# A change to a kernel

A Trainium2 kernel in Tile. Each change is traced through the code before it is run; then its result is given, and at the end why.

## The inputs

From the reference program:

~~~python
kernel_name = 'mk_conv_preact_d2_conv_nhwc768_6fa7ff'
def setup_inputs(seed: int = 0):
    np.random.seed(seed)
    _w = jnp.asarray
    def _rec_inputs():
        import jax
        import jax.numpy as jnp
        _gk = jax.random.key(seed)
        x = -0.0005963 + 1.001 * jax.random.normal(jax.random.fold_in(_gk, 1), (4, 32, 32, 768), jnp.float32)
        return x
    x = _rec_inputs()
    def _L0_conv_setup():
        import jax, jax.numpy as jnp
        import numpy as np
        NUM_HEADS = 12
        def _get_rel_pos(size: int, rel_pos: jnp.ndarray) -> jnp.ndarray:
            coords = jnp.arange(size)[:, None] - jnp.arange(size)[None, :] + (size - 1)
            return rel_pos[coords]
        key = jax.random.key(seed)
        ks = jax.random.split(key, 6)
        C = 768
        hd = C // NUM_HEADS
        H = W = 32
        x = jax.random.normal(ks[0], (4, H, W, C), dtype=jnp.float32)
        Wqkv = jax.random.normal(ks[1], (C, 3 * C), dtype=jnp.float32) * 0.02
        Wproj = jax.random.normal(ks[2], (C, C), dtype=jnp.float32) * 0.02
        bproj = jax.random.normal(ks[3], (C,), dtype=jnp.float32) * 0.02
        rel_pos_h = jax.random.normal(ks[4], (2 * H - 1, hd), dtype=jnp.float32) * 0.02
        rel_pos_w = jax.random.normal(ks[5], (2 * W - 1, hd), dtype=jnp.float32) * 0.02
        return {'x': x, 'Wqkv': Wqkv, 'Wproj': Wproj, 'bproj': bproj, 'rel_pos_h': rel_pos_h, 'rel_pos_w': rel_pos_w}
    _L0_conv_all = _L0_conv_setup()
    _L0_conv_in = {k: v for k, v in _L0_conv_all.items() if k in ('Wqkv', 'Wproj', 'bproj', 'rel_pos_h', 'rel_pos_w', )}
    del _L0_conv_all
    def _L1_conv_setup():
        import jax, jax.numpy as jnp
        import numpy as np
        NUM_HEADS = 12
        def _rel_index(size):
            return jnp.arange(size)[:, None] - jnp.arange(size)[None, :] + (size - 1)
        key = jax.random.key(seed)
        ks = jax.random.split(key, 7)
        B, H, W, C = (192, 14, 14, 768)
        d = C // NUM_HEADS
        L = 2 * 14 - 1
        return {'x': jax.random.normal(ks[0], (B, H, W, C), dtype=jnp.float32), 'qkv_w': jax.random.normal(ks[1], (3 * C, C), dtype=jnp.float32) * 0.02, 'qkv_b': jax.random.normal(ks[2], (3 * C,), dtype=jnp.float32) * 0.02, 'proj_w': jax.random.normal(ks[3], (C, C), dtype=jnp.float32) * 0.02, 'proj_b': jax.random.normal(ks[4], (C,), dtype=jnp.float32) * 0.02, 'rel_pos_h': jax.random.normal(ks[5], (L, d), dtype=jnp.float32) * 0.02, 'rel_pos_w': jax.random.normal(ks[6], (L, d), dtype=jnp.float32) * 0.02}
    _L1_conv_all = _L1_conv_setup()
    _L1_conv_in = {k: v for k, v in _L1_conv_all.items() if k in ('qkv_w', 'qkv_b', 'proj_w', 'proj_b', 'rel_pos_h', 'rel_pos_w', )}
    del _L1_conv_all
    return {
        "x": x,
        "L0_conv_Wqkv": _L0_conv_in["Wqkv"],
        "L0_conv_Wproj": _L0_conv_in["Wproj"],
        "L0_conv_bproj": _L0_conv_in["bproj"],
        "L0_conv_rel_pos_h": _L0_conv_in["rel_pos_h"],
        "L0_conv_rel_pos_w": _L0_conv_in["rel_pos_w"],
        "L1_conv_qkv_w": _L1_conv_in["qkv_w"],
        "L1_conv_qkv_b": _L1_conv_in["qkv_b"],
        "L1_conv_proj_w": _L1_conv_in["proj_w"],
        "L1_conv_proj_b": _L1_conv_in["proj_b"],
        "L1_conv_rel_pos_h": _L1_conv_in["rel_pos_h"],
        "L1_conv_rel_pos_w": _L1_conv_in["rel_pos_w"],
    }
~~~

## The kernel

This version passes the check below.

~~~python
from contextlib import ExitStack
import concourse.bass as bass
import concourse.tile as tile
from concourse import mybir
from concourse._compat import with_exitstack
FP = mybir.dt.float32
AF = mybir.ActivationFunctionType
ALU = mybir.AluOpType
ENGINES = {getattr(mybir.EngineType, e) for e in ("PE", "DVE", "Activation", "Pool", "SP")}
P = 128
B, HW, C = 4, 32, 768
S = HW * HW
NH, D = 12, 64
NC = C // P
NT = S // P
NG, GS = 32, C // 32
EPS = 1e-5
SCALE = D ** -0.5
HALF = 512
LAYERS = 2
NP = NH // 2
FULL = 2 * HW - 1
BIG = 3.0e38
NB = NC // 2
WIDE = HW + 4
ROWS = (slice(0, D), slice(D, P))
UNITS = 35
@with_exitstack
def attention_blocks(ctx: ExitStack, tc: tile.TileContext, a: dict, out: bass.AP):
    nc = tc.nc
    PSUM = bass.MemoryType.PSUM
    const = ctx.enter_context(tc.tile_pool(name="const", bufs=1))
    wpool = ctx.enter_context(tc.tile_pool(name="weights", bufs=1))
    wopool = ctx.enter_context(tc.tile_pool(name="wo", bufs=4))
    upool = ctx.enter_context(tc.tile_pool(name="unit", bufs=UNITS))
    qkpool = ctx.enter_context(tc.tile_pool(name="qk", bufs=2))
    vpool = ctx.enter_context(tc.tile_pool(name="v", bufs=3))
    scpool = ctx.enter_context(tc.tile_pool(name="sc", bufs=6))
    tmppool = ctx.enter_context(tc.tile_pool(name="tmp", bufs=1))
    tbpool = ctx.enter_context(tc.tile_pool(name="tb", bufs=2))
    ptpool = ctx.enter_context(tc.tile_pool(name="pt", bufs=2))
    relpool = ctx.enter_context(tc.tile_pool(name="rel", bufs=3))
    spool = ctx.enter_context(tc.tile_pool(name="sums", bufs=NC // 2))
    small = ctx.enter_context(tc.tile_pool(name="small", bufs=4))
    dram = ctx.enter_context(tc.tile_pool(name="scratch", bufs=1, space=bass.MemoryType.DRAM))
    dram4 = ctx.enter_context(tc.tile_pool(name="scratch4", bufs=5, space=bass.MemoryType.DRAM))
    dram2 = ctx.enter_context(tc.tile_pool(name="scratch2", bufs=2, space=bass.MemoryType.DRAM))
    ps_s = ctx.enter_context(tc.tile_pool(name="ps_s", bufs=2, space=PSUM))
    ps_m = ctx.enter_context(tc.tile_pool(name="ps_m", bufs=2, space=PSUM))
    mid = [dram.tile([C, S], FP, tag=f"mid{b}", name=f"mid{b}") for b in range(B)]
    srcs = [[a["x"][b] for b in range(B)], mid]
    dsts = [mid, [out[b] for b in range(B)]]
    images = [(l, b) for l in range(LAYERS) for b in range(B)]
    NI = len(images)
    NPAIR = NI * NP
    def unit(name):
        return upool.tile([P, HALF], FP, tag="u", name=name)
    xn_of = {im: [[None] * NC, [None] * NC] for im in range(NI)}
    w_of, wv_of, wo_of = {}, {}, {}
    def chunk(rows, c):
        return rows.rearrange("(p c) s -> p c s", c=NC)[:, c, :]
    def load_x(im, c, h):
        l, b = images[im]
        xn_of[im][h][c] = unit(f"xn_{im}_{c}_{h}")
        load_half(xn_of[im][h][c], l, b, c, h)
    def load_half(to, l, b, c, h):
        nc.sync.dma_start(out=to, in_=chunk(srcs[l][b], c)[:, h * HALF : (h + 1) * HALF])
    def weights_of(g, name):
        if (g, name) not in w_of:
            n = NC if name in "ac" else NB
            w_of[g, name] = wpool.tile([P, n, P], FP, tag=f"w{name}", name=f"w{name}_{g}")
        return w_of[g, name]
    def load_w(g, name):
        im, pair = divmod(g, NP)
        src = a[f"wqk{images[im][0]}"][pair, "ac".index(name)]
        nc.sync.dma_start(out=weights_of(g, name), in_=src.rearrange("p (c o) -> p c o", c=NC))
    def load_wv(g):
        im, pair = divmod(g, NP)
        w = wpool.tile([P, NC, 2 * P], FP, tag="wv", name=f"wv_{g}")
        wv_of[g] = w, None
        nc.sync.dma_start(
            out=w, in_=a[f"wv{images[im][0]}"][pair // 2].rearrange("p (c o) -> p c o", c=NC)
        )
    def combine(g, stage):
        wa, wc, t1, t2, t4 = (weights_of(g, name) for name in "ac124")
        sub = lambda to, x, y: nc.gpsimd.tensor_tensor(to, x, y, ALU.subtract)
        if stage == 0:
            sub(t1, wc[:, :NB], wa[:, :NB])
            sub(wc[:, :NB], wc[:, NB:], wc[:, :NB])
        else:
            sub(t2, wc[:, NB:], t1)
            sub(t4, wa[:, NB:], t2)
    def combine_values(g, stage):
        w, t2 = wv_of[g]
        sub = lambda to, x, y: nc.gpsimd.tensor_tensor(to, x, y, ALU.subtract)
        w11, w21 = w[:, :NB, :P], w[:, NB:, :P]
        w12, w22 = w[:, :NB, P:], w[:, NB:, P:]
        if stage == 0:
            sub(w11, w12, w11)
            sub(w12, w22, w12)
        else:
            t2 = wpool.tile([P, NB, P], FP, tag="w2", name=f"wv2_{g}")
            wv_of[g] = w, t2
            sub(t2, w22, w11)
            sub(w21, w21, t2)
    same_group = ptpool.tile([P, 2, 4, NT, 2, HW], FP, tag="pt", name="same_group")
    same_group = same_group.rearrange("p n r k h i -> p (n r k h i)")[:, :P]
    nc.gpsimd.memset(same_group, 1.0)
    for sign, base in ((1, 0), (-1, GS // NC - 1)):
        nc.gpsimd.affine_select(
            out=same_group, in_=same_group, pattern=[[-sign * (GS // NC), NG], [0, GS // NC]],
            compare_op=ALU.is_ge, fill=0.0, base=base, channel_multiplier=sign,
        )
    tabs = []
    for l in range(LAYERS):
        tab = const.tile([P, 2, 2 * HW], FP, tag=f"tab{l}", name=f"tab{l}")
        nc.gpsimd.memset(tab, 0.0)
        for i, ax in enumerate("hw"):
            src = a[f"rel{ax}{l}"]
            n = src.shape[1]
            nc.scalar.dma_start(out=tab[:, i, FULL - n : FULL], in_=src)
            if n < FULL:
                nc.scalar.copy(
                    tab[:, i, : FULL - n],
                    tab[:, i, FULL - n : FULL - n + 1].to_broadcast([P, FULL - n]),
                )
        nc.scalar.mul(tab, tab, 1.0 / SCALE)
        tabs.append(tab.rearrange("p a r -> p (a r)"))
    for c in range(NC):
        for h in range(2):
            load_x(0, c, h)
    for name in "ac":
        load_w(0, name)
    load_wv(0)
    bo = []
    for l in range(LAYERS):
        t = const.tile([P, NC], FP, tag=f"bo{l}", name=f"bo{l}")
        nc.sync.dma_start(out=t, in_=a[f"bo{l}"])
        bo.append(t)
    bqkv = const.tile([P, 3, NP], FP, tag="bqkv", name="bqkv")
    nc.sync.dma_start(out=bqkv, in_=a["bqkv1"].rearrange("p (k n) -> p k n", k=3))
    means = const.tile([P, NI, 2], FP, tag="means", name="means")
    half_stats = {}
    def stats(im, c, i, x):
        if im not in half_stats:
            half_stats[im] = small.tile([P, 2 * NC, 6], FP, tag="st", bufs=2, name=f"st_{im}"), set()
        st, done = half_stats[im]
        nc.vector.bn_stats(st[:, 2 * c + i, :], x)
        done.add((c, i))
        if len(done) == 2 * NC:
            nc.vector.bn_aggr(means[:, im, :], st.rearrange("p n s -> p (n s)"))
    def norm_first():
        for c in range(NC):
            for i in range(2):
                stats(0, c, i, xn_of[0][i][c])
        mean, var = means[:, 0, 0:1], means[:, 0, 1:2]
        work = small.tile([P, NC + 2], FP, tag="nrm", bufs=2, name="nrm_0")
        off, part, inv, shift, root, mid = (work[:, k : k + 1] for k in range(6))
        total = ps_m.tile([P, 2, HALF], FP, tag="m", name="groups_0")[:, :, 0]
        spare = ps_m.tile([P, 2, HALF], FP, tag="m", name="spare_0")
        def busy(x):
            nc.tensor.matmul(spare[:, 0, : x.shape[-1]], lhsT=same_group, rhs=x, start=True, stop=True)
        for c in (NB, NB):
            busy(xn_of[0][1][c])
        nc.tensor.matmul(total[:, 0:1], lhsT=same_group, rhs=mean, start=True, stop=True)
        nc.vector.scalar_tensor_tensor(off, total[:, 0:1], -NC / GS, mean, ALU.mult, ALU.add)
        nc.vector.scalar_tensor_tensor(part, off, off, var, ALU.mult, ALU.add)
        for _ in range(2):
            busy(same_group)
        nc.tensor.matmul(total[:, 1:2], lhsT=same_group, rhs=part, start=True, stop=True)
        for _ in range(4):
            busy(same_group)
        nc.vector.tensor_scalar(mid, total[:, 0:1], NC / GS, None, ALU.mult)
        nc.vector.tensor_scalar(inv, total[:, 1:2], NC / GS, EPS, ALU.mult, ALU.add)
        nc.scalar.activation(root, inv, AF.Sqrt)
        nc.vector.reciprocal(inv, root)
        nc.vector.tensor_scalar(shift, mid, inv, -1.0, ALU.mult, ALU.mult)
        def apply(c, h, scalar):
            x = xn_of[0][h][c]
            if scalar:
                nc.scalar.activation(x, x, AF.Identity, bias=shift, scale=inv)
            else:
                nc.vector.tensor_scalar(x, x, inv, shift, ALU.mult, ALU.add)
        def exponential_table():
            nc.scalar.activation(root, shift, AF.Exp, scale=0.0)
        return apply, exponential_table
    turned = [const.tile([P, HW], FP, tag=f"turned{k}", name=f"turned{k}") for k in range(3)]
    for t in turned:
        nc.gpsimd.memset(t, 0.0)
    def norm(im):
        work = small.tile([P, NC + 2], FP, tag="nrm", bufs=2, name=f"nrm_{im}")
        inv, shift, var = (work[:, k : k + 1] for k in range(3))
        w0, w1, w2 = turned
        n = GS // NC
        by_group = lambda x: x.rearrange("p (g k) -> p g k", k=n)
        def spread(to, x):
            total = work[:, : HW // n]
            nc.vector.tensor_reduce(total, by_group(x), mybir.AxisListType.X, ALU.add)
            nc.vector.tensor_scalar(
                by_group(to), total.unsqueeze(2).to_broadcast([P, HW // n, n]), 1.0 / n, None, ALU.mult
            )
        def group_means():
            nc.vector.tensor_copy(w0[:, :2], means[:, im, :])
            nc.vector.transpose(w1, w0)
            spread(w0, w1)
        def squares():
            nc.gpsimd.tensor_tensor(w1, w1, w0, ALU.subtract)
            nc.gpsimd.tensor_tensor(w1, w1, w1, ALU.mult)
        def group_variances():
            spread(w1, w1)
            nc.vector.transpose(w2, w0)
            nc.vector.transpose(w0, w1)
            nc.vector.tensor_scalar(var, w2[:, 1:2], w0[:, 0:1], EPS, ALU.add, ALU.add)
            nc.scalar.activation(inv, var, AF.Sqrt)
        def inverses():
            nc.vector.reciprocal(inv, inv)
            nc.vector.tensor_scalar(shift, w2[:, 0:1], inv, -1.0, ALU.mult, ALU.mult)
        def apply(c, h):
            x = xn_of[im][h][c]
            nc.scalar.activation(x, x, AF.Identity, bias=shift, scale=inv)
        return {6: group_means, 7: group_variances, 0: inverses}, squares, apply
    sum_tiles = {}
    def sums(im, which, c, engine=nc.gpsimd):
        x0, x1 = xn_of[im]
        if which != 1:
            sum_tiles[im, which, c] = spool.tile(
                [P, HALF], FP, tag=f"s{which}", name=f"s{which}_{im}_{c}"
            )
        s = lambda k: sum_tiles[im, k, c]
        to, x, y = {
            1: lambda: (x1[c], x1[c], x1[c + NB]),
            2: lambda: (s(2), x1[c], x0[c]),
            3: lambda: (s(3), x0[c], x1[c]),
            4: lambda: (s(4), x0[c + NB], s(2)),
        }[which]()
        engine.tensor_tensor(to, x, y, ALU.add if which == 1 else ALU.subtract)
    qk_of, v_of, rel_of, t_of = {}, {}, {}, {}
    class Crossed:
        def __init__(self, make):
            self.make, self.parts = make, None
        def part(self):
            self.parts = self.parts or self.make()
            self.last = next(self.parts, None)
        def between(self, scalar=False):
            x = self.last[:, 0:1]
            if scalar:
                nc.scalar.copy(x, x)
                return
            nc.vector.tensor_reduce(x, x, mybir.AxisListType.X, ALU.max)
    def crossed(t, pairs, two, kept=1):
        n = len(pairs)
        for half in range(2):
            for at in range(n):
                at = n - 1 - at if half else at
                for h in range(2):
                    h = h ^ half
                    to, w, x = two(t, pairs[at], h, ROWS[h ^ half])
                    nc.tensor.matmul(
                        to, lhsT=w, rhs=x, start=at == half == 0, stop=at == 0 and half == 1
                    )
            if half == 0:
                yield two(t, pairs[n - 1], 1, slice(0, P))[kept]
    def products(g, kind):
        im, pair = divmod(g, NP)
        wa, wc, t1, t2, t4 = (weights_of(g, name) for name in "ac124")
        x0, x1 = xn_of[im]
        s2, s3, s4 = ([sum_tiles.get((im, k, c)) for c in range(NB)] for k in (2, 3, 4))
        bias = images[im][0] > 0
        if kind == 0:
            for which, tag in enumerate("qk"):
                qk_of[g, which] = qkpool.tile([P, S], FP, tag=tag, name=f"{tag}_{g}")
        q, k = qk_of[g, 0], qk_of[g, 1]
        t = ps_m.tile([P, 2, HALF], FP, tag="m", name=f"pj_{g}_{kind}")
        ops = {
            0: ((wa, x0), (wa[:, NB:], x0[NB:])),
            1: ((t2, s2), (wc, s3)),
            2: ((t1, x1), (t4, x1[NB:])),
            3: ((wc[:, NB:], s4),),
        }[kind]
        if kind == 3:
            w, x = ops[0]
            for c in range(NB):
                for h, rows in enumerate(ROWS):
                    nc.tensor.matmul(
                        t[:, h, :], lhsT=w[rows, c, :], rhs=x[c][rows, :],
                        start=(c == 0), stop=(c == NB - 1),
                    )
        else:
            yield from crossed(t, range(NB), lambda t, c, h, rows: (
                t[:, h, :], ops[h][0][rows, c, :], ops[h][1][c][rows, :]
            ))
        qs = [q[:, :HALF], q[:, HALF:]]
        ks = [k.rearrange("p (a m) -> p a m", a=4)[:, :, i * P : (i + 1) * P] for i in range(2)]
        ts = [t[:, h, :] for h in range(2)]
        turned = lambda x: x.rearrange("p (m a) -> p a m", a=4)
        kept = qs[1].rearrange("p (a m) -> p a m", a=4)
        def add(to, x, y, which=None):
            if which is None or not bias:
                nc.vector.tensor_tensor(to, x, y, ALU.add)
            else:
                nc.vector.scalar_tensor_tensor(
                    to, x, bqkv[:, which, pair : pair + 1], y, ALU.add, ALU.add
                )
        ts = [turned(x) for x in ts]
        if kind == 0:
            nc.scalar.copy(kept, ts[0])
            add(turned(qs[0]), ts[1], kept, 0)
            early_positions.append(lambda: positions(g, 0))
        elif kind == 1:
            add(ks[0], ts[0], kept)
            add(ks[1], ts[1], ks[0])
        elif kind == 2:
            add(turned(qs[1]), ts[1], ks[1], 0)
            add(ks[0], ts[0], ks[0])
            add(ks[1], ts[0], ks[1], 1)
        else:
            add(ks[0], ts[0], ks[0], 1)
            add(ks[0], ts[1], ks[0])
            if g + 1 < NPAIR:
                later.append(lambda: load_w(g + 1, "c"))
    def values(g, kind):
        im = g // NP
        w, w2 = wv_of[g]
        x0, x1 = xn_of[im]
        s2, s3, s4 = ([sum_tiles.get((im, k, c)) for c in range(NB)] for k in (2, 3, 4))
        if kind in (0, 3):
            v_of[g + kind // 3] = vpool.tile([P, NT, P], FP, tag="v", name=f"v_{g + kind // 3}")
        w11, w21 = w[:, :NB, :P], w[:, NB:, :P]
        w12, w22 = w[:, :NB, P:], w[:, NB:, P:]
        blocks = range(4)
        t = ps_m.tile([P, 2, 4, P], FP, tag="m", name=f"pv_{g}_{kind}")
        if kind == 3:
            for b in blocks:
                for c in range(NB):
                    for h, rows in enumerate(ROWS):
                        nc.tensor.matmul(
                            t[:, h, b, :], lhsT=s4[c][rows, b * P : (b + 1) * P], rhs=w22[rows, c, :],
                            start=(b, c) == (0, 0), stop=(b, c) == (3, NB - 1),
                        )
        else:
            ops = {
                0: ((w11, x0), (w21, x0[NB:])),
                1: ((w2, s2), (w12, s3)),
                2: ((w11, x1), (w21, x1[NB:])),
            }[kind]
            yield from crossed(t, [(b, c) for b in blocks for c in range(NB)], lambda t, bc, h, rows: (
                t[:, h, bc[0], :], ops[h][1][bc[1]][rows, bc[0] * P : (bc[0] + 1) * P],
                ops[h][0][rows, bc[1], :],
            ), 2)
        y00, y10 = v_of[g][:, :4], v_of[g][:, 4:]
        if kind:
            y01, y11 = v_of[g + 1][:, :4], v_of[g + 1][:, 4:]
        ts = [t[:, h] for h in range(2)]
        add = lambda to, x, y: nc.vector.tensor_tensor(to, x, y, ALU.add)
        if kind == 0:
            nc.scalar.copy(y10, ts[0])
            add(y00, ts[1], y10)
        elif kind == 3:
            add(y01, ts[0], y10)
            add(y01, ts[1], y01)
        elif kind == 1:
            add(y11, ts[0], y10)
            add(y01, ts[0], y01)
            add(y11, ts[1], y11)
        else:
            add(y10, ts[1], y11)
            add(y01, ts[0], y01)
            add(y11, ts[0], y11)
            if g + 2 < NPAIR:
                later.append(lambda: load_wv(g + 2))
    def positions(g, i):
        l = images[g // NP][0]
        q = qk_of[g, 0]
        if i == 0:
            t_of[g] = dram2.tile([2 * P, HALF], FP, tag="tdr", name=f"tdr_{g}")
        ps = ps_m.tile([P, 2, 4, P], FP, tag="m", name=f"tp_{g}_{i}")
        for j in range(4):
            for h in range(2):
                rows = slice(h * D, (h + 1) * D)
                at = 4 * i + j
                nc.tensor.matmul(
                    ps[:, h, j, :], lhsT=q[rows, at * P : (at + 1) * P], rhs=tabs[l][rows, :],
                    start=True, stop=True,
                )
        t = tmppool.tile([P, 2 * HW, 2, 4], FP, tag="tmp", name=f"t_{g}_{i}")
        nc.scalar.copy(t, ps[:, :, :, 2 * HW :].rearrange("p h j r -> p r h j"))
        raw = tmppool.tile([P, 2, 4, WIDE], FP, tag="raw", name=f"raw_{g}_{i}")
        first = ps[:, :, 0, 2 * HW - WIDE - 4 * 4 * i : 2 * HW - 4 * 4 * i]
        nc.scalar.copy(
            raw, bass.AP(first.tensor, first.offset, [first.ap[0], first.ap[1], [P - 4, 4], [1, WIDE]])
        )
        return lambda: place_positions(g, i, t, raw)
    def place_positions(g, i, t, raw):
        nc.scalar.dma_start(
            out=t_of[g][i * P : (i + 1) * P, :], in_=t.rearrange("p r h j -> p (r h j)")
        )
        both = relpool.tile([P, 2, 2, 4, HW], FP, tag="rel", name=f"rel_{g}_{i}")
        rel, turned = both[:, 0], both[:, 1].rearrange("p h j r -> p (h j r)")
        rel_of[g, i] = rel, turned
        for y in range(4):
            rows = slice(y * HW, (y + 1) * HW)
            nc.scalar.copy(rel[rows], raw[rows, :, :, WIDE - 1 - HW - y : WIDE - 1 - y])
        later.append(lambda: diagonals(g, i))
    def diagonals(g, i):
        td = t_of[g]
        for y in range(4):
            src = bass.AP(
                td.tensor, td.offset + (i * P + HW * y) * HALF + (HW - 1) * 8,
                [[HALF - 8, HW], [1, 8 * HW]],
            )
            (nc.scalar if y % 2 and not g + i else nc.sync).dma_start(
                out=rel_of[g, i][1][y * HW : (y + 1) * HW], in_=src
            )
    sc_of, st_of, tb_of, pt_of, attn_of = {}, {}, {}, {}, {}
    def biases(g, n):
        (rel, turned), m = rel_of[g, n // 4], n % 4
        turned = turned.rearrange("p (l a h j) -> p h j a l", a=4, h=2, j=4)
        for h in range(2):
            sc = scpool.tile([P, HW, HW], FP, tag="sc", name=f"sc_{g}_{n}_{h}")
            sc_of[g, n, h] = sc
            shape = [P, 4, HW, 8]
            nc.gpsimd.tensor_tensor(
                sc.rearrange("p (a k) (u l) -> p a (k u) l", a=4, l=8),
                rel[:, h, m, :].unsqueeze(1).unsqueeze(3).to_broadcast(shape),
                turned[:, h, m].unsqueeze(2).to_broadcast(shape),
                ALU.add,
            )
    def scores(g, n):
        q, k = qk_of[g, 0], qk_of[g, 1]
        ps = [ps_s.tile([P, S], FP, tag="s", name=f"s_{g}_{n}_{h}") for h in range(2)]
        for i in range(2):
            cols = slice(i * HALF, (i + 1) * HALF)
            for h in range(2):
                rows = slice(h * D, (h + 1) * D)
                nc.tensor.matmul(
                    ps[h][:, cols], lhsT=q[rows, n * P : (n + 1) * P], rhs=k[rows, cols],
                    start=True, stop=True,
                )
        return lambda: exponentials(g, n, ps)
    def exponentials(g, n, ps):
        scale = SCALE if g // NP < B else SCALE * SCALE
        st = small.tile([P, 3, 2], FP, tag="sm", name=f"sm_{g}_{n}")
        st_of[g, n] = st
        for h in range(2):
            sc = sc_of[g, n, h].rearrange("p k j -> p (k j)")
            nc.vector.tensor_tensor_reduce(
                out=sc, in0=ps[h], in1=sc, scale=-scale, scalar=BIG, op0=ALU.add, op1=ALU.min,
                accum_out=st[:, 0, h : h + 1],
            )
            nc.scalar.activation(
                sc, sc, AF.Exp, bias=st[:, 0, h : h + 1], scale=-1.0,
                accum_out=st[:, 1, h : h + 1],
            )
    def divide(g, n):
        st = st_of[g, n]
        last = g + 1 == NPAIR
        nc.vector.reciprocal(st[:, 2, :], st[:, 1, :])
        for h in range(2):
            sc = sc_of[g, n, h].rearrange("p k j -> p (k j)")
            if h == 0 and n in (2, 4) and not last:
                nc.gpsimd.tensor_scalar(sc, sc, st[:, 2, h : h + 1], 1.0, ALU.mult, ALU.mult)
            else:
                nc.scalar.mul(sc, sc, st[:, 2, h : h + 1])
    def turn(g, n):
        tb = tbpool.tile([P, HW, 2, HW], FP, tag="tb", name=f"tb_{g}_{n}")
        for h in range(2):
            nc.vector.transpose(tb[:, :, h, :], sc_of[g, n, h])
        td = dram4.tile([P, S * 2], FP, tag="td", name=f"td_{g}_{n}")
        nc.sync.dma_start(out=td, in_=tb.rearrange("p k h i -> p (k h i)"))
        behind[(2, 1, 1, 0)[n % 4]].append(lambda queue=None: read_back(g, n, td, queue))
    def read_back(g, n, td, queue=None):
        quarter, u = divmod(n, 2)
        if u == 0:
            pt_of[g, quarter] = ptpool.tile(
                [P, 2, 4, NT, 2, HW], FP, tag="pt", name=f"pt_{g}_{quarter}"
            )
        (queue or nc.sync).dma_start(
            out=pt_of[g, quarter][:, u].rearrange("p r k h i -> p r (k h i)"),
            in_=td.rearrange("(r j) (a t) -> (j a) r t", r=4, a=4),
        )
    def weigh(g, quarters):
        if quarters[0] % 2 == 0:
            attn_of.setdefault(g, []).append(unit(f"attn_{g}_{quarters[0] // 2}"))
        n = len(quarters)
        av = ps_m.tile([P, S], FP, tag="m", name=f"av_{g}_{quarters[0]}")[:, : n * 2 * P]
        for at, quarter in enumerate(quarters):
            for k in range(NT):
                for h in range(2):
                    rows = slice(h * D, (h + 1) * D)
                    nc.tensor.matmul(
                        av[rows, at * 2 * P : (at + 1) * 2 * P], lhsT=v_of[g][:, k, rows],
                        rhs=pt_of[g, quarter].rearrange("p n r k h i -> p (n r) k h i")[:, :, k, h, :],
                        start=(k == 0), stop=(k == NT - 1),
                    )
        at = quarters[0] % 2 * 2 * P
        to = attn_of[g][quarters[0] // 2][:, at : at + n * 2 * P]
        im, pair = divmod(g, NP)
        if images[im][0] == 0:
            nc.vector.tensor_copy(to, av)
        else:
            nc.vector.tensor_scalar(to, av, bqkv[:, 2, pair : pair + 1], None, ALU.add)
    CUTS = [0, NC // 2, NC - 1, NC]
    LAST = NI - 1
    tables = {}
    def combined(l, o, stage, held={}):
        if stage == 0:
            tables[l, o] = dram.tile([4, P, NB * P], FP, tag=f"tw{l}_{o}", name=f"tw_{l}_{o}")
            held[l, o] = [unit(f"t{k}_{l}_{o}")[:, : NB * P] for k in range(4)]
            for k, t in enumerate(held[l, o]):
                nc.sync.dma_start(
                    out=t, in_=a[f"wo{l}"][o + k % 2 * NB][:, k // 2 * NB * P : (k // 2 + 1) * NB * P]
                )
            return
        b11, b12, b21, b22 = held[l, o]
        sub = lambda to, x, y: nc.gpsimd.tensor_tensor(to, x, y, ALU.subtract)
        if stage == 1:
            sub(b11, b12, b11)
            sub(b12, b22, b12)
        elif stage == 2:
            sub(b22, b22, b11)
            sub(b21, b21, b22)
        else:
            for k, t in enumerate((b11, b22, b12, b21)):
                nc.sync.dma_start(out=tables[l, o][k], in_=t)
    order = [
        (im, kind, o) for im in range(LAST)
        for kind, o in ("a0", "a1", "a2", "b0", "b1", "b2", "c0", "c1", "d0", "c2", "d1", "d2")
    ]
    order = [(im, kind, int(o)) for im, kind, o in order]
    order_of = {group: at for at, group in enumerate(order)}
    out_weights = {}
    def fetch_out(at):
        if at >= len(order):
            if at < len(order) + 2:
                fetch(3 + 4 * (at - len(order)))
            return
        im, kind, o = order[at]
        l = images[im][0]
        raw = lambda k: a[f"wo{l}"][o + k % 2 * NB][:, k // 2 * NB * P : (k // 2 + 1) * NB * P]
        made = lambda k: tables[l, o][k - 1]
        out_weights[im, kind, o] = []
        for k, src in enumerate({
            "a": lambda: (raw(0), made(3)), "b": lambda: (raw(2), made(2)),
            "c": lambda: (made(1), made(4)), "d": lambda: (raw(3),),
        }[kind]()):
            w = wopool.tile([P, NB, P], FP, tag="wo", name=f"wo_{im}_{kind}{o}_{k}")
            nc.sync.dma_start(out=w, in_=src.rearrange("p (c o) -> p c o", o=P))
            out_weights[im, kind, o].append(w)
    s3_of, kept_x, kept_y = {}, {}, {}
    def out_sums(im, which, c):
        part = lambda k, i: attn_of[im * NP + k * NB + c][i]
        if which == 3:
            s3_of[im, c] = unit(f"os3_{im}_{c}")
        to, x, y, op = {
            3: lambda: (s3_of[im, c], part(0, 0), part(0, 1), ALU.subtract),
            1: lambda: (part(0, 1), part(0, 1), part(1, 1), ALU.add),
            2: lambda: (part(0, 0), part(0, 1), part(0, 0), ALU.subtract),
            4: lambda: (part(1, 0), part(1, 0), part(0, 0), ALU.subtract),
        }[which]()
        nc.gpsimd.tensor_tensor(to, x, y, op)
    def out_product(im, kind, o):
        l = images[im][0]
        ws = out_weights[im, kind, o]
        half = lambda p, i: [attn_of[im * NP + p * NB + c][i] for c in range(NB)]
        t = ps_m.tile([P, 2, HALF], FP, tag="m", name=f"o{kind}_{im}_{o}")
        if kind == "d":
            for c in range(NB):
                for h, rows in enumerate(ROWS):
                    nc.tensor.matmul(
                        t[:, h, :], lhsT=ws[0][rows, c, :], rhs=half(1, 0)[c][rows],
                        start=(c == 0), stop=(c == NB - 1),
                    )
        else:
            xs = {
                "a": lambda: (half(0, 0), [s3_of[im, c] for c in range(NB)]),
                "b": lambda: (half(1, 0), half(0, 0)),
                "c": lambda: (half(0, 1), half(1, 1)),
            }[kind]()
            yield from crossed(t, range(NB), lambda t, c, h, rows: (
                t[:, h, :], ws[h][rows, c, :], xs[h][c][rows]
            ))
        t0, t1 = t[:, 0, :], t[:, 1, :]
        add = lambda to, x, y: nc.vector.tensor_tensor(to, x, y, ALU.add)
        def with_bias(to, x, y, o):
            nc.vector.scalar_tensor_tensor(to, x, bo[l][:, o : o + 1], y, ALU.add, ALU.add)
        if kind == "a":
            kept_x[o], kept_y[o] = unit(f"ox_{im}_{o}"), unit(f"oy_{im}_{o}")
            nc.vector.tensor_copy(kept_x[o], t0)
            add(kept_y[o], t1, kept_x[o])
        elif kind == "b":
            x, y, r = kept_x[o], kept_y[o], unit(f"or_{im}_{o}_0")
            with_bias(r, t0, x, o)
            add(x, t1, x)
            add(y, t1, y)
            complete(im, o, 0, r, 4 if o == 2 else 1)
        elif kind == "c":
            x, y, r = kept_x[o], kept_y[o], unit(f"or_{im}_{o}_1")
            add(x, t0, x)
            with_bias(r, t1, y, o)
            with_bias(y, t0, y, o + NB)
            complete(im, o, 1, r, 14 if o == 2 else 1)
            complete(im, o + NB, 1, y, 14 if o == 2 else 2)
        else:
            x = kept_x[o]
            with_bias(x, t0, x, o + NB)
            add(x, t1, x)
            complete(im, o + NB, 0, x, (3, 6, 14)[o])
        at = order_of[im, kind, o]
        ahead_by = {"d0": (2, 3), "c2": (3,), "d1": (), "d2": (2,)}
        for k in ahead_by.get(f"{kind}{o}", (2,)):
            early.append(lambda k=k: fetch_out(at + k))
    def complete(im, o, i, r, delay):
        l, b = images[im]
        if im + 1 == LAST and delay > 4:
            delay = 2
        def load():
            res = unit(f"res_{im}_{o}_{i}")
            load_half(res, l, b, o, i)
            at_sums.setdefault(here[0] + 1, []).append(lambda: add(res))
        def add(res):
            nc.gpsimd.tensor_tensor(res, res, r, ALU.add)
            at_start.setdefault(here[0] + 1, []).append(lambda: store(res))
        def store(res):
            nc.sync.dma_start(out=chunk(dsts[l][b], o)[:, i * HALF : (i + 1) * HALF], in_=res)
            if l + 1 < LAYERS:
                at_stats.setdefault(here[0], []).append(lambda: stats(im + B, o, i, res))
        at_start.setdefault(here[0] + delay, []).append(load)
    at_start, at_sums, at_stats, here = {}, {}, {}, [0]
    parts = [(o, i) for o in range(NC) for i in range(2)]
    res_of, sum_of = {}, {}
    fetched = [0, 0]
    def fetch(upto):
        l, b = images[LAST]
        while fetched[0] <= min(upto, len(parts) - 1):
            o, i = parts[fetched[0]]
            if i == 0:
                w = wopool.tile([P, NB, P], FP, tag="wo", name=f"wo_{LAST}_{o}")
                nc.sync.dma_start(
                    out=w, in_=a[f"wo{l}"][o][:, : NB * P].rearrange("p (c o) -> p c o", o=P)
                )
                for c in range(NB):
                    wo_of[LAST, o, c] = w[:, c, :]
            res_of[o, i] = unit(f"res_{LAST}_{o}_{i}")
            load_half(res_of[o, i], l, b, o, i)
            fetched[0] += 1
    def fetch_last():
        l = images[NI - 1][0]
        src = a[f"wo{l}"].rearrange("o p (c k) -> c p o k", c=NC)
        for c in range(NC // 2, NC):
            if c + 1 < NC:
                w = weights_of(NPAIR, "ac"[c - NC // 2])
            else:
                w = wpool.tile([P, NC, 2 * P], FP, tag="wv", name=f"w_last_{c}")[:, :, :P]
            nc.sync.dma_start(out=w, in_=src[c])
            for o in range(NC):
                wo_of[NI - 1, o, c] = w[:, o, :]
    def project_out_two(o):
        t = ps_m.tile([P, 2, HALF], FP, tag="m", name=f"oo_{o}")
        yield from crossed(t, range(NB), lambda t, c, i, rows: (
            t[:, i, :], wo_of[LAST, o, c][rows], attn_of[LAST * NP + c][i][rows],
        ))
        for i in range(2):
            put_result(0, o, i, t[:, i, :])
    def project_out(p, o, i):
        c0, c1 = CUTS[p : p + 2]
        t = ps_m.tile([P, S], FP, tag="m", name=f"o_{p}_{o}_{i}")[:, :HALF]
        for c in range(c0, c1):
            nc.tensor.matmul(
                t, lhsT=wo_of[LAST, o, c], rhs=attn_of[LAST * NP + c][i],
                start=(c == c0), stop=(c == c1 - 1),
            )
            if c < c1 - 1:
                yield True
        put_result(p, o, i, t)
        yield True
    def put_result(p, o, i, t):
        l, b = images[LAST]
        if p == 0:
            sum_of[o, i] = to = res_of[o, i]
            nc.vector.scalar_tensor_tensor(to, t, bo[l][:, o : o + 1], to, ALU.add, ALU.add)
        else:
            to = sum_of[o, i]
            nc.vector.tensor_tensor(to, t, to, ALU.add)
        if p == 2:
            nc.sync.dma_start(out=chunk(dsts[l][b], o)[:, i * HALF : (i + 1) * HALF], in_=to)
        if p == 0 and i == 1:
            fetch(2 * o + 9)
    early, later, early_positions = [], [], []
    behind = [[], [], [], []]
    def run(todo):
        while todo:
            todo.pop(0)()
    def prepare(g):
        first, kinds = (g - 1, (1, 2)) if g % 2 else (g, (0, 3))
        groups = {f"G{kind}": Crossed(lambda kind=kind: products(g, kind)) for kind in range(4)}
        for k, kind in enumerate(kinds):
            groups[f"V{k}"] = Crossed(lambda kind=kind: values(first, kind))
        return groups
    out_plan = {
        0: ("b0", "b1", None), 1: ("b2", "c0", None), 2: ("c1", "", "d0"), 3: ("c2", "d1", "d2"),
        4: ("a0", "", ""), 5: ("a1", "a2", None),
    }
    def out_groups(g):
        im, pair = divmod(g, NP)
        plan = out_plan[pair]
        if im == LAST and pair >= 4:
            make = [lambda o=o: project_out_two(o) for o in range(2)] if pair == 4 else [None, None]
        else:
            at = im if pair >= 4 else im - 1
            if at < 0:
                return {}
            make = [
                (lambda name=name: out_product(at, name[0], int(name[1]))) if name else None
                for name in plan if name is not None
            ]
        groups = [make_one and Crossed(make_one) for make_one in make]
        if len(groups) == 2:
            groups.append(groups[1])
        return dict(zip(("O0", "O1", "O next"), groups))
    def put_out(p, groups):
        return [(project_out(p, at // 2, at % 2), CUTS[p + 1] - CUTS[p]) for at in groups]
    def take(groups, n):
        while groups and n > 0:
            group, count = groups[0]
            if next(group, None) is None:
                groups.pop(0)
            else:
                groups[0] = (group, count - 1)
                n -= 1
        while groups and groups[0][1] == 0:
            for _ in groups.pop(0)[0]:
                pass
    streams = [(0, n) for n in range(6)] + [(1, 3), (1, 4), (2, 4), (2, 5), (3, 2), (3, 3)]
    loads = {
        (3, 5): ((0, 0),), (3, 6): ((0, 3),), (4, 0): ((0, 1), (0, 4)), (4, 1): ((1, 0), (1, 1), (0, 2)),
        (4, 2): ((1, 3), (1, 4), (0, 5)), (4, 3): ((1, 2), (1, 5)),
    }
    streams = {at: divmod(k, 2) for k, at in enumerate(streams)}
    out_sum_steps = {
        (4, 1): (0, 3, 0), (4, 2): (0, 3, 1), (4, 3): (0, 3, 2), (5, 2): (0, 1, 0), (5, 4): (0, 1, 1),
        (0, 3): (1, 1, 2), (0, 1): (1, 2, 0), (0, 2): (1, 2, 1), (0, 4): (1, 2, 2),
    }
    combining = {}
    for k in range(LAYERS * NB):
        for stage in range(4):
            combining.setdefault(NT + 4 * k + stage + (stage > 0), []).append((k // NB, k % NB, stage))
    applies = {
        1: ((0, 0), (0, 3)), 2: ((0, 1), (0, 4)), 3: ((1, 0), (1, 1), (0, 2)),
        4: ((1, 3), (1, 4), (0, 5)), 5: ((1, 2), (1, 5)),
    }
    sum_steps = {
        (4, 4): ((3, 0), (3, 1)),
        (4, 5): ((1, 0), (2, 0), (4, 0)),
        (4, 6): ((1, 1), (2, 1), (4, 1)),
        (4, 7): ((3, 2), (1, 2)),
        (5, 0): ((2, 2),),
        (5, 1): ((4, 2),),
    }
    with tc.manual_schedule(engines=ENGINES):
        apply, exponential_table = norm_first()
        for stage in range(2):
            combine(0, stage)
        for h in range(2):
            for c in range(NB):
                apply(c, h, False)
                apply(c + NB, h, True)
        exponential_table()
        for c in range(NB):
            sums(0, 3, c, nc.vector)
        for which in (1, 4):
            for c in range(NB):
                if which == 4:
                    sums(0, 2, c, nc.vector)
                sums(0, which, c)
        now = prepare(0)
        def both(*names):
            for name in names:
                now[name].part()
            for name in names:
                now[name].between(scalar="G0" in names)
            for name in names:
                now[name].part()
        both("G0", "V0")
        placing = [early_positions.pop()()]
        run(placing)
        both("G1", "G2")
        later.pop(0)()
        for stage in range(2):
            combine_values(0, stage)
        load_w(1, "a")
        now["G3"].part()
        positions(0, 1)()
        run(later)
        run(later)
        ahead = prepare(1)
        biases(0, 0)
        scores(0, 0)()
        ahead["G0"].part()
        ahead["G0"].between()
        divide(0, 0)
        biases(0, 1)
        held = []
        same = {
            0: ("O1 previous", "G0", "V0"), 4: ("G1", "G3", "G2"), 5: ("G2", "O0"),
            7: ("O0", "O1", "G0 next"),
        }
        plans = {**same, 1: ("V0", "V1"), 3: ("V1", "G1")}, {**same, 1: ("V0",), 3: ("G1", "V1")}
        first_plan = {
            **same, 0: ("G0", "V3"), 1: ("V0",), 2: ("V0", "V1"), 3: ("V1", "G1"),
        }
        before = {"V3": now["V1"]}
        units = [(g, n) for g in range(NPAIR) for n in range(NT)]
        for at, (g, n) in enumerate(units):
            im, pair = divmod(g, NP)
            end = im == LAST
            here[0] = at
            if n == 0:
                now = dict(ahead) if g + 1 < NPAIR else {}
                ahead = prepare(g + 2) if g + 2 < NPAIR else {}
                if g + 1 < NPAIR:
                    now.update(out_groups(g))
                now["O1 previous"], now["V3"] = before.get("O next"), before.get("V3")
                now["G0 next"] = ahead.get("G0")
                before = now
                if pair == 3 and not end:
                    stages, squares, apply = norm(im + 1)
                todo = []
                if g + 1 == NPAIR:
                    fetch_last()
                    todo = put_out(0, range(4, 12)) + put_out(1, range(12))
                    todo += put_out(2, range(0, 12, 2))
            shares = [3, 6, 0, 6, 6, 6, 0, 6]
            if not end:
                for h, c in loads.get((pair, n), ()):
                    load_x(im + 1, c, h)
            if (pair, n) in streams and im + 1 < B:
                c, i = streams[pair, n]
                x = unit(f"stream_{im + 1}_{c}_{i}")
                load_half(x, 0, im + 1, c, i)
                at_stats.setdefault(at + 2, []).append(
                    lambda im=im, c=c, i=i, x=x: stats(im + 1, c, i, x)
                )
            for part in combining.get(at, []):
                if part[2] % 3 == 0:
                    combined(*part)
            if (pair, n) == (4, 0) and im == 0:
                fetch_out(0)
                fetch_out(1)
            if n == 3 and 0 < g + 1 < NPAIR - 1:
                later.append(lambda: load_w(g + 2, "a"))
            if n not in (2, 6) or at == 2:
                for group in held:
                    group.between()
                held = []
            run(at_start.pop(at, []))
            run(early)
            early, later = later, early
            if at + 2 < len(units):
                biases(*units[at + 2])
            if pair == 2 and n < NB and im:
                out_sums(im - 1, 4, n)
            exps = scores(*units[at + 1]) if at + 1 < len(units) else None
            if n == 7:
                placing = []
            if n == 7 and g + 1 < NPAIR:
                placing.append(positions(g + 1, 1))
            if exps:
                exps()
            if n in (2, 7):
                run(placing)
            run(behind[0])
            behind.append(behind.pop(0))
            if (pair, n) in ((3, 7), (4, 0)) and not end:
                stages[n]()
            pieces = [now[name] for name in (plans[pair % 2] if g else first_plan).get(n, ()) if now.get(name)]
            if n == 0 and len(pieces) == 2:
                pieces.insert(0, None)
            def run_part(k):
                if k < len(pieces) and pieces[k]:
                    group = pieces[k]
                    started = group.parts is not None
                    group.part()
                    if not started and group.last is not None:
                        held.append(group)
            run_part(0)
            turn(g, n)
            done = 2 if n == 0 else len(pieces) if n == 1 or (n, pair % 2) == (3, 0) else 1
            for k in range(1, done):
                run_part(k)
            if n == 1:
                placing = [positions_of() for positions_of in early_positions]
                early_positions.clear()
            if (n, pair % 2) == (3, 0):
                for group in held:
                    group.between(scalar=True)
                held = []
            if at + 1 < len(units):
                divide(*units[at + 1])
            if n in (0, 1) and g + 1 < NPAIR:
                combine(g + 1, n)
            if n in (3, 5) and pair % 2 and g + 1 < NPAIR:
                combine_values(g + 1, n // 4)
            if pair == 4 and not end:
                for h, c in applies.get(n, ()):
                    apply(c, h)
            if not end:
                for which, c in sum_steps.get((pair, n), ()):
                    sums(im + 1, which, c)
            if (pair, n) in out_sum_steps:
                back, which, c = out_sum_steps[pair, n]
                if 0 <= im - back < LAST:
                    out_sums(im - back, which, c)
            for part in combining.get(at, []):
                if part[2] % 3:
                    combined(*part)
            run(at_sums.pop(at, []))
            run(at_stats.pop(at, []))
            if (pair, n) == (3, 6) and not end:
                stages[n]()
                squares()
            if (n, pair % 2) == (3, 1):
                for group in held:
                    group.between()
                held = []
            for k in range(done, len(pieces)):
                run_part(k)
            take(todo, shares[n])
            if n == 6:
                weigh(g, (0, 1))
            elif n == 2 and g:
                weigh(g - 1, (2, 3))
        for reads in behind:
            for read in reads:
                read(nc.scalar)
        take(todo, 24)
        for quarter in (2, 3):
            weigh(NPAIR - 1, (quarter,))
        todo = put_out(2, range(1, 12, 2))
        take(todo, len(todo))
def kernel(
    x, L0_conv_Wqkv, L0_conv_Wproj, L0_conv_bproj, L0_conv_rel_pos_h, L0_conv_rel_pos_w,
    L1_conv_qkv_w, L1_conv_qkv_b, L1_conv_proj_w, L1_conv_proj_b, L1_conv_rel_pos_h,
    L1_conv_rel_pos_w,
):
    import concourse.bacc as bacc
    import numpy as np
    from concourse.bass_utils import run_bass_kernel_spmd
    def by_pair(w):
        w = w.reshape(P, NC, 3, NP, P)[:, :, :2]
        return w.transpose(3, 2, 0, 1, 4).reshape(NP, 2, P, NC * P)
    def by_two(w):
        w = w[:, 2 * C :].reshape(P, NC, NP // 2, 2 * P)
        return w.transpose(2, 0, 1, 3).reshape(NP // 2, P, NC * 2 * P)
    def by_output(w):
        return w.reshape(NC, P, P, NC).transpose(3, 1, 0, 2).reshape(NC, P, NC * P)
    def table(r):
        r = np.asarray(r)[::-1].T
        return np.concatenate([r, r], axis=0)
    arrays = {
        "x": np.asarray(x).reshape(B, S, C).transpose(0, 2, 1),
        "wqk0": by_pair(np.asarray(L0_conv_Wqkv)),
        "wqk1": by_pair(np.asarray(L1_conv_qkv_w).T),
        "wv0": by_two(np.asarray(L0_conv_Wqkv)),
        "wv1": by_two(np.asarray(L1_conv_qkv_w).T),
        "wo0": by_output(np.asarray(L0_conv_Wproj)),
        "wo1": by_output(np.asarray(L1_conv_proj_w).T),
        "bqkv1": np.asarray(L1_conv_qkv_b).reshape(3 * NP, P).T,
        "bo0": np.asarray(L0_conv_bproj).reshape(P, NC),
        "bo1": np.asarray(L1_conv_proj_b).reshape(P, NC),
        "relh0": table(L0_conv_rel_pos_h),
        "relw0": table(L0_conv_rel_pos_w),
        "relh1": table(L1_conv_rel_pos_h),
        "relw1": table(L1_conv_rel_pos_w),
    }
    arrays = {n: np.ascontiguousarray(v) for n, v in arrays.items()}
    nc = bacc.Bacc("TRN2", target_bir_lowering=False, num_devices=1, dynamic_dma_scratch_size=1024)
    aps = {n: nc.dram_tensor(f"in_{n}", v.shape, FP, kind="ExternalInput").ap() for n, v in arrays.items()}
    out = nc.dram_tensor("out", (B, C, S), FP, kind="ExternalOutput").ap()
    with tile.TileContext(nc) as tc:
        attention_blocks(tc, aps, out)
    r = run_bass_kernel_spmd(nc, [{f"in_{n}": v for n, v in arrays.items()}], core_ids=[0])
    got = r.results[0]["out"]
    return np.ascontiguousarray(got.transpose(0, 2, 1)).reshape(B, HW, HW, C)
~~~

## The check

Each version is built for the chip and then run in the instruction-level simulator with its race detector on. The run must end, and the outputs must be finite and agree with the reference within bounds. A version can fail by a data race, a semaphore race, a deadlock, NaN or inf, wrong values, a read of memory that it has not written, or a refusal by the build. The simulator fills memory that was never written with NaN and refuses most reads of bytes that still belong to an earlier tile. Tile gives a tile its slot at its first write; tiles of one tag take their slots in the order in which the code first writes them, while other ready work may be reordered; a deadlock over slots is found when the kernel is built.

## Change 1, to the kernel above

~~~diff
--- before.py
+++ after.py
@@ -453,14 +453,10 @@
             )
     def divide(g, n):
         st = st_of[g, n]
-        last = g + 1 == NPAIR
         nc.vector.reciprocal(st[:, 2, :], st[:, 1, :])
         for h in range(2):
             sc = sc_of[g, n, h].rearrange("p k j -> p (k j)")
-            if h == 0 and n in (2, 4) and not last:
-                nc.gpsimd.tensor_scalar(sc, sc, st[:, 2, h : h + 1], 1.0, ALU.mult, ALU.mult)
-            else:
-                nc.scalar.mul(sc, sc, st[:, 2, h : h + 1])
+            nc.scalar.mul(sc, sc, st[:, 2, h : h + 1])
     def turn(g, n):
         tb = tbpool.tile([P, HW, 2, HW], FP, tag="tb", name=f"tb_{g}_{n}")
         for h in range(2):
@@ -522,6 +518,23 @@
         else:
             for k, t in enumerate((b11, b22, b12, b21)):
                 nc.sync.dma_start(out=tables[l, o][k], in_=t)
+    def single(l, o, which):
+        if which == 1:
+            tables[l, o] = dram.tile([4, P, NB * P], FP, tag=f"tw{l}_{o}", name=f"tw_{l}_{o}")
+        raw = lambda k: a[f"wo{l}"][o + k % 2 * NB][:, k // 2 * NB * P : (k // 2 + 1) * NB * P]
+        made = lambda k: tables[l, o][k - 1]
+        x, y = (unit(f"t{k}_{l}_{o}_{which}")[:, : NB * P] for k in range(2))
+        for to, at in zip((x, y), {
+            1: lambda: (raw(1), raw(0)), 2: lambda: (raw(3), made(1)),
+            4: lambda: (raw(2), made(2)), 3: lambda: (raw(3), raw(1)),
+        }[which]()):
+            nc.sync.dma_start(out=to, in_=at)
+        at_sums.setdefault(here[0] + 2, []).append(
+            lambda: nc.gpsimd.tensor_tensor(x, x, y, ALU.subtract)
+        )
+        at_start.setdefault(here[0] + 3, []).append(
+            lambda: nc.sync.dma_start(out=made(which), in_=x)
+        )
     order = [
         (im, kind, o) for im in range(LAST)
         for kind, o in ("a0", "a1", "a2", "b0", "b1", "b2", "c0", "c1", "d0", "c2", "d1", "d2")
@@ -741,9 +754,11 @@
         (0, 3): (1, 1, 2), (0, 1): (1, 2, 0), (0, 2): (1, 2, 1), (0, 4): (1, 2, 2),
     }
     combining = {}
-    for k in range(LAYERS * NB):
-        for stage in range(4):
-            combining.setdefault(NT + 4 * k + stage + (stage > 0), []).append((k // NB, k % NB, stage))
+    for k in range(NB):
+        for stage, after in enumerate((0, 2, 3, 4)):
+            combining.setdefault(NT + 2 + 10 * k + after, []).append((0, k, stage))
+    singles = [(o, which) for o in range(NB) for which in (1, 2, 4, 3)]
+    singles = {3 * NP * NT + 5 * k: single for k, single in enumerate(singles)}
     applies = {
         1: ((0, 0), (0, 3)), 2: ((0, 1), (0, 4)), 3: ((1, 0), (1, 1), (0, 2)),
         4: ((1, 3), (1, 4), (0, 5)), 5: ((1, 2), (1, 5)),
@@ -843,6 +858,8 @@
             for part in combining.get(at, []):
                 if part[2] % 3 == 0:
                     combined(*part)
+            if at in singles:
+                single(LAYERS - 1, *singles[at])
             if (pair, n) == (4, 0) and im == 0:
                 fetch_out(0)
                 fetch_out(1)
~~~

### Trace

1. The diff, hunk by hunk.
 - `divide`: the branch for `n in (2, 4)` on `nc.gpsimd` goes; every half is `nc.scalar.mul` on `sc`, with `st[:, 2, h]` as scale.
 - `single`: new. It takes two tiles of tag "u" (pool `unit`, 35 slots), loads them on sync, subtracts on gpsimd two steps on, and stores to `tables[l, o]` three steps on.
 - `combining`: layer 0 only, at 10, 12, 13, 14, then +10 and +20.
 - `singles`: `at` = 144, 149, ..., 199, in the order (o, which) with which = 1, 2, 4, 3.
 - Loop: `single(LAYERS - 1, ...)` runs before the fetches and before `run(at_start.pop(at, []))`.

2. `divide`. ScalarE takes a [P,1] scale, and both operands are SBUF fp32. The reciprocal on DVE precedes it through `st`. The value is the same product. This closes.

3. Values in `single`. In `combined`, b11 = raw(0), b12 = raw(1), b21 = raw(2), b22 = raw(3). It stores made(1) = raw1-raw0, made(2) = raw3-made1, made(3) = raw3-raw1, made(4) = raw2-made2. `single` gives which 1: raw1-raw0; 2: raw3-made1; 4: raw2-made2; 3: raw3-raw1. All four agree. Every lambda belongs to its own call, so late binding does no harm.

4. Is each table written before its read? For o = 0, made(1) is stored at 147 and read at 149; made(2) is stored at 152 and read at 154. The last store is issued at 202. The first layer-1 fetch is a0 of im 4, three ahead of c2, which finishes at (3,7) of im 4, `at` = 223. Layer 0: the stores come at 14, 24 and 34. a0 and a1 are fetched at 32, and a2 only after a0's product at 39. Tile orders the DRAM accesses. This closes.

5. Does pool `unit` still hold everything? Layer 1's work moved from an early stretch into im 3 and im 4, so the live "u" tiles are counted. Lifetimes:
 - xn: 12 per image; x0 ends with G0 at (4,0), x1 with G2 at (4,5).
 - attn: one at (p,6), one at (p+1,2); the previous image's twelve live until s4 at (2,0..2), c2 and d2.
 - kept: two each at a0 (4,7), a1 (5,7) and a2 (next 0,0).
 - or: from b0 at (0,7), b1 at (1,0); its res loads one step later, `add` frees or one step after that, and `store` follows one more step on.

6. `at` = 174 (3,6), im 3: xn 12, next xn 2, attn(3) 6, attn(2) 9, kept 3, sum 32; the single makes 34, and attn at the end of the step 35. It fits. c2 at (3,7) then frees six through PE before its `or` is written.

7. `at` = 179 (4,3): xn x1 6, next xn 12, attn 8, os3 3, kept 3, or 1, sum 33; the single makes 35. At 181 the res load for d1 would be the 36th. It waits on sync for G2's second half or the gpsimd subtract of that step. Both need only earlier loads, so this is a stall that ends.

8. `at` = 154 (1,2): xn 12, attn(2) 12, kept 6, attn(3) 1, res0, or1, res1, sum 34. The single's x makes 35, and y waits. The store of res0 sits behind y on sync, but `add(res1)` on gpsimd at 154 frees or1. Its load was issued at 153, and `biases(156)` needs only `turn(153)` and diagonals issued at 153. The stall ends.

9. Last single, `at` = 199, which is 192 + 7, im 4, pair 0, n = 7. Live before it: xn(4) 12; attn(3) 12, as the last came at (0,2); kept 6, as a2 finished at (0,0); attn(4) 1 from (0,6). That is 31. os3 ended with a2, d2's res was stored at 192, and the single of 194 was stored at 197. The single takes x and y: 33. b0 finishes in step 199 and writes `unit(f"or_{im}_{o}_0")`: 34.

10. `at` = 200 (pair 1, n = 0). `run(at_start...)` loads res for b0: 35, full. Then `run_part(0)`: `pieces` is ("O1 previous", "G0", "V0"), and "O1 previous" is `before.get("O next")`, the b1 group of im 3 from `out_plan[0]`. Its second half ends in `with_bias(r, t0, x, o)` on DVE, the first write of a fresh unit: the 36th. DVE waits for a slot.

11. Who can free one? x and y of the single: the subtract is in `at_sums[201]`, on gpsimd. or0: `add(res)` is in `at_sums[201]`, on gpsimd. res0: its store is in `at_start[202]`. xn, kept and attn(3) are needed for many steps. attn(4) is needed until much later. So every near release sits on gpsimd in step 201 or after it.

12. Can gpsimd reach those lines? In step 201 it first issues `biases(*units[at + 2])`, unit 203, which writes two "sc" tiles. Pool `sc` has 6 slots, held by units 200, 201 and 202, two each. The oldest pair is freed by `turn(200)`, transposes on DVE. The code has `run_part(0)` and then `turn(g, n)`, so those transposes stand behind b1's `with_bias` on DVE. `tc.manual_schedule(engines=ENGINES)` names all five engines, so the printed order is taken as each engine's order, and the Trainium skill states that VectorE's queue is strict FIFO. The loop is: DVE `with_bias` needs a unit slot; the slot needs gpsimd past `biases(203)`; that needs an sc slot; that needs `turn(200)` on DVE.

13. Does the former code meet the same loop? There the count at b1's write is 31 + or0 + res0 + or1 = 34, and the res load at 201 makes 35, exactly `UNITS`. In im 1 and im 2 the streams of (0,0..5) have ended by (0,7). The two extra units at 199 are what overrun it. In im 3 the single of 149 has its subtract at 151 and its store at 152, so b1 there still finds a slot.

14. Weighing: values, table order and operands close; the stalls at 154 and 181 resolve; the step at 200 needs 36 of 35 slots, with every release behind the waiting engine. The forecast is a deadlock over slots, found when the kernel is built. The remaining doubt is the unit count, where one tile less would pass.

Verdict before the run: it deadlocks (chance of passing: 15 in 100).

### Result

The version deadlocked.

~~~text
DeadlockException: Deadlock detected!
Tile sc_20_2_0_11247 (needed by I-11248, InstTensorTensor from kernel.py::422) is waiting for a slot of tag 'sc' of pool 'sc' (bufs=6); all of that tag's slots are held by sc_19_7_0_11060, sc_19_7_1_11062, sc_20_0_0_11104, sc_20_0_1_11106, sc_20_1_0_11167, sc_20_1_1_11169.
Tile or_2_2_0_11210 (needed by I-11211, InstTensorScalarPtr from kernel.py::598) is waiting for a slot of tag 'u' of pool 'unit' (bufs=35); all of that tag's slots are held by attn_12_0_7297, attn_12_1_7598, attn_13_0_7829, attn_13_1_8151, attn_14_0_8386, attn_14_1_8680, attn_15_0_8925, attn_15_1_9273, attn_16_0_9524, attn_16_1_9803, attn_17_0_10035, attn_17_1_10367, attn_18_0_10594, attn_18_1_10900, attn_19_0_11127, ox_2_0_9604, ox_2_1_10116, ox_2_2_10186, oy_2_0_9605, oy_2_1_10117, oy_2_2_10187, t0_1_0_3_11162, t1_1_0_3_11163, xn_3_0_0_8843, xn_3_0_1_9124, xn_3_1_0_9043, xn_3_1_1_9126, xn_3_ [cut]
Tile pj_21_0_11234 (needed by I-11235, InstMatmult from kernel.py::258) is waiting for a slot of tag 'm' of pool 'ps_m' (bufs=2); all of that tag's slots are held by ob_2_2_11095, oc_2_0_11222.
If the tiles on a line above must be live at the same time, raise bufs= for their tag or give some of them another tag.
  line 996, in kernel: with tile.TileContext(nc) as tc:
~~~

## Trying a fix

The loop of steps 10 to 12 strikes earlier, at `at` = 159, which step 13 passed over. The single of 159 puts t0_1_0_3 and t1_1_0_3 on xn 12, attn 15 and kept 6: 35 (the "u" line is cut; twelve xn_3 tiles are likely). In `run_part(0)`, b2's `with_bias` on DVE needs or_2_2_0, before `turn(19, 7)`. On gpsimd, sc_20_2_0 waits for sc_19_7, and the single's subtract stands behind it at 161. The pj_21_0 line follows from this. The line with `5 * k` set it off; its starts 189 and 199 also reach 36 at a1 and b1, and 154, 169 and 179 overrun in code order. A repair must start singles only where two more tiles fit for their whole lifetime; SBUF need not grow.

~~~diff
--- before.py
+++ after.py
@@ -759,5 +759,5 @@
             combining.setdefault(NT + 2 + 10 * k + after, []).append((0, k, stage))
     singles = [(o, which) for o in range(NB) for which in (1, 2, 4, 3)]
-    singles = {3 * NP * NT + 5 * k: single for k, single in enumerate(singles)}
+    singles = dict(zip((128, 134, 138, 144, 148, 165, 172, 176, 182, 186, 192, 196), singles))
     applies = {
         1: ((0, 0), (0, 3)), 2: ((0, 1), (0, 4)), 3: ((1, 0), (1, 1), (0, 2)),
~~~

Recounted in code order, the windows of the new starts reach at most 34 of 35 units, so none of their own allocations needs a later release. Streams into im 3 end before 128. Starts lie at least four steps apart, so each made table is stored before its next read; the last store, at 199, precedes the first layer-1 fetch. The remaining risk is a miscounted lifetime, or a second fault after 159, for instance in ScalarE's new order; the balance favours passing. Chance of passing: 85 in 100.

The patched version passed the check.

The pass confirms that the new starts remove the slot cycle and that the tables are ready in time; the patched version was not run on a chip. The patch cures the fault: the singles still run one by one, now from image 2 on, and the diff adds no wait. It gives up the even five-step spacing and the start in image 3. The first build got past 154, since it gave slots to the single's tiles of 159; so a start that runs over in code order need not fail, and the "must" before the patch is too strict. Whether 169, 179, 189 or 199 would each have failed was not tested.

## Why change 1 failed

With the printed order kept on each engine and the pool full, the releases that a write waits for may not all stand behind instructions that need work placed after that write on its own engine. The rule comes from the code and the message. Before the change, layer 1's tables were made in image 0, with no earlier image's outputs in the pool, so b2's result in image 3 was the 34th unit and DVE went on to `turn`.

On a chip. The build stops while the instructions are being ordered, so no program exists and nothing reaches a chip.

The trace in hindsight. Step 12 decided it: its cycle is the message's. The place is wrong. Step 14 puts the failure at "the step at 200", b1 in image 4; the build stops earlier, on b2 in image 3. Step 13 tested image 3 only at b1 and went past the next single but one; its reason for b1 there stands. The full count at 200, 31 + 2 + or0 + res0 = 35 before b1's write, agrees with the code but was not run, since the build stopped first. The build got past 154, which fits step 8. Step 11 is inexact: the subtract frees only the single's y, x goes with its store on sync at 202, and res0 goes with `stats` on DVE at 202; all of these still come after the blocked lines of 201. The patched version has no single at 199, so the predicted second place is gone too.

To carry over. When short-lived tiles are spread over new steps of a manually ordered kernel, count the pool at every step where any engine first writes a tile of that tag, not only at the last one. For each write that finds the pool full, check whether some release can come without work that stands after that write on its engine.
